# A change to a kernel

A Trainium2 kernel in raw Bass. Each change is traced through the code before it is run; then its result is given, and at the end why.

## The inputs

From the reference program:

~~~python
kernel_name = 'mk_decoder_postln_d4_seqx_r8_f91a09'
~~~

The reference program's inputs, by name, type and shape:

~~~text
x: float32 [16, 128, 256]
ctx_2048: float32 [16, 128, 256]
mask_BxS2_bk0: bool [16, 128]
L0_attn_Wq: float32 [256, 256]
L0_attn_Wk: float32 [256, 256]
L0_attn_Wv: float32 [256, 256]
L0_attn_Wo: float32 [256, 256]
L0_ffn_router_w: float32 [256, 16]
L0_ffn_router_b: float32 [16]
L0_ffn_expert_w: float32 [256, 256]
L0_ffn_expert_b: float32 [256]
L1_attn_w_qkvz: float32 [6144, 256]
L1_attn_w_ba: float32 [32, 256]
L1_attn_conv_w: float32 [4096, 4]
L1_attn_dt_bias: float32 [16]
L1_attn_A_log: float32 [16]
L1_attn_norm_weight: float32 [128]
L1_attn_w_out: float32 [256, 2048]
L1_xattn_time_decay: float32 [256]
L1_xattn_time_first: float32 [256]
L1_ffn_gate_w: float32 [16, 256]
L1_ffn_w_gate: float32 [16, 256, 176]
L1_ffn_w_up: float32 [16, 256, 176]
L1_ffn_w_down: float32 [16, 176, 256]
L1_ffn_sw_gate: float32 [256, 352]
L1_ffn_sw_up: float32 [256, 352]
L1_ffn_sw_down: float32 [352, 256]
L2_attn_wq: float32 [2048, 256]
L2_attn_wk: float32 [512, 256]
L2_attn_wv: float32 [512, 256]
L2_attn_wo: float32 [256, 2048]
L2_xattn_W_qkv: float32 [768, 256]
L2_xattn_W_o: float32 [256, 256]
L2_xattn_beta_q: float32 []
L2_xattn_beta_k: float32 []
L2_xattn_gate: float32 []
L2_xattn_log_tau: float32 []
L2_ffn_w_gate_up: float32 [1408, 256]
L2_ffn_w_down: float32 [256, 704]
L3_attn_w_qkv: float32 [256, 768]
L3_attn_b_qkv: float32 [768]
L3_attn_w_out: float32 [256, 256]
L3_attn_b_out: float32 [256]
L3_xattn_Wh: float32 [2, 128, 128]
L3_xattn_wg_w: float32 [256, 256]
L3_xattn_wo_w: float32 [256, 256]
L3_xattn_gn_gamma: float32 [256]
L3_xattn_gn_beta: float32 [256]
L3_ffn_w1: float32 [1024, 256]
L3_ffn_w2: float32 [256, 1024]
~~~

## The kernel

This version passes the check below. Parts that the changes do not touch are left out, as marked.

~~~python
from contextlib import ExitStack
import math
import numpy as np
import concourse.bass as bass
from concourse import mybir
F32 = mybir.dt.float32
BF16 = mybir.dt.bfloat16
U32 = mybir.dt.uint32
I32 = mybir.dt.int32
U8 = mybir.dt.uint8
ALU = mybir.AluOpType
ACT = mybir.ActivationFunctionType
AX = mybir.AxisListType
B, S, D = 16, 128, 256
DC = D // 128
TOK = B * S
GROUP = 4
NEG = -1.0e30
class Shared:
    def __init__(self, nc, ctx, dram):
        self.nc, self.dram = nc, dram
        self.turn_next = True
        def sb(name, shape, dt=F32):
            return ctx.enter_context(nc.sbuf_tensor(name, shape, dt))
        self.x = sb("x_tok", [128, B, D])
        self.xT = sb("x_chan", [128, DC, TOK])
        self.mem = sb("ctx_tok", [128, B, D])
        self.memT = sb("ctx_chan", [128, DC, TOK])
        self.ident = sb("ident", [128, 128])
        self.identb = sb("identb", [128, 128], BF16)
        self.ones = sb("ones", [128, 128])
        self.ahead = {}
        self.stats = sb("ln_stats_buf", [128, B, 6])
        self.moments = sb("ln_moments_buf", [128, B, 2])
# ... lines 35 to 40 stand in the diff
        flat = t[:, at:at + math.prod(shape)]
        if len(shape) == 1:
            return flat
        if len(shape) == 2:
            return flat.rearrange("p (a b) -> p a b", a=shape[0])
        return flat.rearrange("p (a b c) -> p a b c", a=shape[0], b=shape[1])
    if sublayer is layer1_wkv:
        first = ctx.enter_context(g.nc.sbuf_tensor("weights_ahead", [128, 2048], F32))
        g.ahead.update({
            "l1f_gw": part(first, 0, DC, 32), "l1f_consts": part(first, 64, 538), "l1f_swgu": part(first, 602, DC, 2, SHARED),
            "l2x_wq": part(first, 0, DC, D), "l2x_knobs": part(first, 512, 4)})
# ... lines 52 to 57 left out
class Layer:
# ... lines 59 to 68 left out
    def sb(self, name, shape, dt=F32):
        return self.ctx.enter_context(self.nc.sbuf_tensor(f"{self.name}_{name}", shape, dt))
# ... lines 71 to 73 left out
    def sem_set(self, names):
        return {n: self.sem(n) for n in names.split()}
# ... lines 76 to 80 left out
def pe_turn_x(pe, g, ready, turned, turned_out, first=0, stop=None, elsewhere=0):
    nc = g.nc
    for n in range(first, stop or TURNS) if g.turn_next else ():
        c, t0 = n % DC, n // DC * GROUP
# ... lines 85 to 91 left out
def act_turn_x(act, g, turned, turned_out, first=0, stop=None):
    nc = g.nc
    for n in range(first, stop or TURNS) if g.turn_next else ():
        c, t0 = n % DC, n // DC * GROUP
# ... lines 96 to 122 left out
    V = g.nc.vector
# ... lines 124 to 145 left out
HEADS, HD = 16, 16
PAIR = 2
def per_tile(L, name, shape, dt=F32):
# ... lines 149 to 153 left out
def narrow_attention(nc, g, name, rotary):
    HALF_HEADS = HEADS // 2
    RING = 4
    EARLY = 12
    with Layer(nc, name) as L:
# ... lines 159 to 169 left out
        qT = L.sb("qT", [128, 2, 4, 128])
        kT = L.sb("kT", [128, 2, 4, 128])
        vals = L.sb("vals", [128, RING, HEADS, 32])
# ... lines 173 to 175 left out
        oT = L.sb("oT", [128, DC, 128])
# ... lines 177 to 180 left out
        s = L.sem_set("loaded w_loaded wo_loaded xT0_loaded xT1_loaded xT2_loaded xT3_loaded x_loaded ctx_loaded zeroed ones_made mask_made biased qk_proj v_proj qk_out v_out rope_products roped packed qT_out kT_out "
                      "scores filled maxed shifted exped probs_turned probs_out pv wide_out back inverted normed "
                      "o_turned o_out out added ln_stats ln_mean ln_var ln_sqrt ln_inverted ln_out x_turned x_turned_out")
        ps = g.ps
# ... lines 185 to 191 left out
        def _(sp):
            d = g.dram
            def load_channels(n):
                sp.dma_start(g.xT[:, :, n * 512:(n + 1) * 512], d["xT"][n].rearrange("p (c t) -> p c t", c=DC)).then_inc(s[f"xT{n}_loaded"], 16)
            if rotary:
                load_channels(0)
            sp.dma_start(w[:].rearrange("p c n -> p (c n)"), d[f"{name}_w"]).then_inc(s["w_loaded"], 16)
            if rotary:
                sp.dma_start(g.ident[:], d["ident"]).then_inc(s["loaded"], 16)
                sp.dma_start(ropes[:], d["ropes"]).then_inc(s["loaded"], 16)
            else:
                sp.dma_start(bias[:], d["l3a_bias"].broadcast_to([128, 4 * D])).then_inc(s["loaded"], 16)
                sp.dma_start(fill[:], d["causal_fill"]).then_inc(s["loaded"], 16)
            sp.dma_start(maskf[:], d["causal"]).then_inc(s["loaded"], 16)
# ... lines 206 to 209 left out
            if rotary:
                sp.dma_start(g.x[:].rearrange("p b d -> p (b d)"), d["x"]).then_inc(s["x_loaded"], 16)
                sp.dma_start(g.mem[:].rearrange("p b d -> p (b d)"), d["ctx"]).then_inc(s["ctx_loaded"], 16)
                sp.dma_start(g.memT[:].rearrange("p c t -> p (c t)"), d["ctxT"]).then_inc(s["ctx_loaded"], 16)
                sp.wait_ge(s["ctx_loaded"], 32)
        @block.gpsimd
        def _(pool):
            nc.gpsimd.memset(rot[:], 0.0).then_inc(s["zeroed"], 1)
            nc.gpsimd.memset(vals[:], 1.0).then_inc(s["ones_made"], 1)
            if rotary:
                nc.gpsimd.memset(g.ones[:], 1.0).then_inc(s["ones_made"], 1)
            else:
                pool.wait_ge(s["loaded"], 48)
                nc.gpsimd.tensor_tensor(g.x[:], g.x[:], bc(bias[:, 3 * D:], 1, B), ALU.add).then_inc(s["biased"], 1)
        @block.scalar
        def _(act):
# ... lines 226 to 233 left out
            def values_moved(i):
# ... lines 235 to 237 left out
                A(vals[:, i % RING, :, 0:HD], ps[:, 5, 0:D].rearrange("p (h e) -> p h e", h=HEADS), ACT.Copy).then_inc(s["v_out"], 1)
            def packed(i):
                act.wait_ge(s["packed"], i + 1)
                A(qT[:, i % 2], ps[:, 4, :].rearrange("p (q n) -> p q n", n=128), ACT.Copy).then_inc(s["qT_out"], 1)
                A(kT[:, i % 2], ps[:, 5, :].rearrange("p (q n) -> p q n", n=128), ACT.Copy).then_inc(s["kT_out"], 1)
            def exps(i, h):
                act.wait_ge(s["shifted"], 2 * i + h + 1)
                A(heads(probs, h), heads(shifted, h), ACT.Exp, scale=HD ** -0.5).then_inc(s["exped"], 1)
# ... lines 246 to 251 left out
            def output_moved(i):
                act.wait_ge(s["o_turned"], i + 1)
                A(oT[:], ps[:, 7, 0:D].rearrange("p (c n) -> p c n", c=DC), ACT.Copy).then_inc(s["o_out"], 1)
# ... lines 255 to 363 left out
        def _(pe):
            mm_, turn = nc.tensor.matmul, nc.tensor.transpose
# ... lines 366 to 386 left out
            def scores(i):
                pe.wait_ge(s["qT_out"], i + 1)
                pe.wait_ge(s["kT_out"], i + 1)
                if i:
                    pe.wait_ge(s["probs_out"], 2 * i)
                for n in range(4):
                    mm_(ps[:, n, :], g.identb[:], maskb[:].rearrange("p h n -> p (h n)"), start=True, stop=False)
                for q in range(4):
                    for n in range(4):
                        rows = slice(32 * n, 32 * n + 32)
                        mm = mm_(ps[:, n, q * 128:(q + 1) * 128], qT[rows, i % 2, q, :], kT[rows, i % 2, q, :], start=False, stop=q == 3)
                mm.then_inc(s["scores"], 1)
# ... lines 399 to 470 left out
def layer0_cross(nc, g):
    QUADS = B // GROUP
    EARLY = 12
    with Layer(nc, "l0x") as L:
# ... lines 475 to 484 left out
        ps = g.ps
# ... lines 486 to 500 left out
        def _(pe):
            def scores(q):
                for i in range(q * GROUP, (q + 1) * GROUP):
                    for c in range(DC):
                        mm = nc.tensor.matmul(ps[:, 2 + q, i % 4 * 128:(i % 4 + 1) * 128], g.xT[:, c, i * 128:(i + 1) * 128],
                                              g.memT[:, c, i * 128:(i + 1) * 128], start=c == 0, stop=c == 1)
                mm.then_inc(s["scores"], 1)
# ... lines 508 to 602 left out
def layer0_ffn(nc, g):
    SEGS = 8
    LONG = TOK // SEGS
    with Layer(nc, "l0f") as L:
# ... lines 607 to 626 left out
        gate = L.sb("gate", [128, LONG])
# ... lines 628 to 632 left out
        ps = g.ps
# ... lines 634 to 745 left out
            V.tensor_scalar(above[:], score[:], least[:, 0:1], None, ALU.is_gt).then_inc(s["chain"], 1)
            V.tensor_scalar(equal[:], score[:], least[:, 0:1], None, ALU.is_equal).then_inc(s["chain"], 1)
# ... lines 748 to 800 left out
KH, VH = 8, 16
# ... lines 802 to 808 left out
def layer1_delta(nc, g):
    with Layer(nc, "l1a") as L:
# ... lines 811 to 829 left out
        e, aT, att, al, vt, z, go, oT, uw = (L.sb(n, [128, VH, 128]) for n in "e aT att al vt z go oT uw".split())
# ... lines 831 to 837 left out
        blk_mem, y_mem, yT_mem = (nc.dram_tensor(f"l1a_{n}_mem", (8, VH, BLK, BLK), F32, kind="Internal").ap() for n in ("blk", "y", "yT"))
# ... lines 839 to 850 left out
        ps = g.ps
# ... lines 852 to 1191 left out
        def _(act):
# ... lines 1193 to 1221 left out
            def square(i, h):
# ... lines 1223 to 1325 left out
        def _(v):
# ... lines 1327 to 1332 left out
            def convolve(i, first, step):
                for u in range(first, first + 2):
                    if step == 0:
                        v.wait_ge(s["tap"], 4 * i + u + 1)
                    else:
                        v.wait_ge(s["conv_chain"], 8 * i + 2 * first + 2 * (step - 1) + u % 2 + 1)
# ... lines 1339 to 1347 left out
            v.wait_ge(s["loaded"], 16 * 3)
# ... lines 1349 to 1447 left out
            def gate(i, h):
# ... lines 1449 to 1451 left out
            def sum_gated(i, h):
                v.wait_ge(s["gsq"], 2 * i + h + 1)
                V.tensor_reduce(ss[:, HALF * h:HALF * h + HALF], heads(oT, h), AX.X, ALU.add).then_inc(s["gsum"], 1)
# ... lines 1455 to 1515 left out
            v.wait_ge(s["zeroed"], 3)
# ... lines 1517 to 1544 left out
            for h in range(2):
                gate(last, h)
# ... lines 1547 to 1551 left out
                V.reciprocal(now, now).then_inc(s["g_inverted"], 1)
                v.wait_ge(s["g_inverted"], h + 1)
                V.tensor_tensor(heads(go, h), heads(go, h), bc(now, 2, 128), ALU.mult).then_inc(s["normed"], 1)
            apply(0)
# ... lines 1556 to 1561 stand in the diff
        td = L.sb("td", [128, DC])
        decay, gap, fresh, keep, num, den, qv = (L.sb(n, [128, TOK]) for n in "decay gap fresh keep num den qv".split())
        old, new = (L.sb(n, [128, DC, TOK]) for n in "old new".split())
        top, aa, bb = (L.sb(n, [128, TOK + 1]) for n in "top aa bb".split())
# ... lines 1566 to 1572 stand in the diff
        START = -1.0e38
        QUADS = B // GROUP
# ... lines 1575 to 1587 stand in the diff
                sp.dma_start(g.moe_sums[n].rearrange("(t p) n -> p t n", p=128), bc(zero[:], 1, B + 1)).then_inc(s["sums_cleared"], 16)
# ... lines 1589 to 1602 stand in the diff
                else:
                    pe.wait_ge(s["y_made"], 2 + n % QUADS // 2)
                    pe.wait_ge(s["added"], n - QUADS + 1)
                for j in range(GROUP):
# ... lines 1607 to 1611 left out
            pe_turn_x(pe, g, s["ln_out"], s["x_turned"], s["x_turned_out"], first=TURNS // 2, elsewhere=EARLY)
        @block.scalar
        def _(act):
            A = nc.scalar.activation
            def slopes(c):
                act.wait_ge(s["slopes_made"], 1)
# ... lines 1618 to 1626 stand in the diff
                act.wait_ge(s["keep_arg"], c + 1)
                A(keep[:], keep[:], ACT.Exp, scale=-1.0).then_inc(s["keep_made"], 1)
                if c == 0:
                    slopes(1)
                    act.wait_ge(s["knots_made"], 1)
                A(new[:, c], gap[:], ACT.Relu, bias=less[:, c:c + 1], scale=-1.0).then_inc(s["new_arg"], 1)
                A(old[:, c], gap[:], ACT.Relu, bias=tf[:, c:c + 1]).then_inc(s["old_arg"], 1)
                act.wait_ge(s["new_arg"], c + 1)
# ... lines 1635 to 1640 stand in the diff
                    act.wait_ge(s["den_made"], 2 * c + h + 1)
                    A(piece(den, h), piece(den, h), ACT.Ln).then_inc(s["den_ln"], 1)
# ... lines 1643 to 1648 stand in the diff
            act_sqrt(act, g, s, EARLY, B, 2)
            act_turn_x(act, g, s["x_turned"], s["x_turned_out"])
        @block.vector
        def _(v):
            V = nc.vector
            count = [0]
            def link(ins):
                count[0] += 1
                ins.then_inc(s["chain"], 1)
                v.wait_ge(s["chain"], count[0])
            starts = slice(0, TOK, S)
            now = slice(1, TOK + 1)
            def find_gap(c):
                k = g.xT[:, c, :]
                v.wait_ge(s["slopes"], c + 1)
                link(V.memset(decay[:, starts], START))
                V.tensor_tensor_scan(top[:, now], decay[:], k, 0.0, ALU.add, ALU.max).then_inc(s["top_made"], 1)
                v.wait_ge(s["top_made"], c + 1)
                link(V.tensor_tensor(gap[:], k, top[:, 0:TOK], ALU.subtract))
                link(V.memset(gap[:, starts], -START))
            def weights_of_state(c):
                w = td[:, c:c + 1]
                V.tensor_scalar(fresh[:], gap[:], w, 0.0, ALU.subtract, ALU.min).then_inc(s["fresh_arg"], 1)
                V.tensor_scalar(keep[:], gap[:], w, 0.0, ALU.subtract, ALU.max).then_inc(s["keep_arg"], 1)
            def scans(c):
                v.wait_ge(s["fresh_made"], c + 1)
                V.tensor_tensor(fv[:], fresh[:], g.memT[:, c, :], ALU.mult).then_inc(s["fv_made"], 1)
                v.wait_ge(s["keep_made"], c + 1)
# ... lines 1677 to 1686 left out
            v.wait_ge(s["exped"], 1)
            V.tensor_scalar(td[:], td[:], -1.0, None, ALU.mult).then_inc(s["slopes_made"], 1)
            V.tensor_scalar(less[:], tf[:], -1.0, None, ALU.mult).then_inc(s["knots_made"], 1)
# ... lines 1690 to 1695 left out
            v.wait_ge(s["old_made"], 1)
            link(V.tensor_tensor(den[:], old[:, 0], bb[:, 0:TOK], ALU.mult))
            V.tensor_tensor(den[:], den[:], new[:, 0], ALU.add).then_inc(s["den_made"], 2)
            V.tensor_tensor(qv[:], new[:, 0], g.memT[:, 0, :], ALU.mult).then_inc(s["qv_made"], 1)
# ... lines 1700 to 1708 left out
            v.wait_ge(s["old_made"], 2)
# ... lines 1710 to 1713 left out
            V.tensor_tensor(qv[:], new[:, 1], g.memT[:, 1, :], ALU.mult).then_inc(s["qv_made"], 1)
# ... lines 1715 to 1738 left out
def layer1_moe(nc, g):
    QUADS = B // GROUP
    CHUNKS = (128, 128, SHARED - 256)
    SLOT_HI, SLOT_LO = 8, 16
    RING = 8
    EARLY = 12
    BATCH = EXPERTS // 4
    with Layer(nc, "l1f") as L:
# ... lines 1747 to 1765 left out
        before = L.sb("before", [128, EXPERTS, B + 1], BF16)
# ... lines 1767 to 1794 left out
        s = L.sem_set("next_loaded swd_loaded tabled score_padded taken_padded restart_ones restart_made oneb_made zeroed "
# ... lines 1796 to 1800 left out
        w_loaded = [L.sem(f"w{n}_loaded") for n in range(4)]
        fetched = [L.sem(f"fetched{e}") for e in range(EXPERTS)]
        y_loaded = [L.sem(f"y{q}_loaded") for q in range(QUADS)]
        ps = g.ps
        block = L.block()
        @block.sync
        def _(sp):
            d = g.dram
            sp.dma_start(rows_by_tile[:, 0:B, 0:D], g.x[:]).then_inc(s["x_put"], 16)
            sp.wait_ge(s["zeroed"], 1)
            sp.dma_start(rows_in[TOK:TOK + 128, :], zero[:]).then_inc(s["pad_put"], 16)
            for n in range(4):
# ... lines 1813 to 1815 left out
                sp.dma_start(wgu[:, e].rearrange("p e c h n -> p (e c h n)"), d["l1f_wgu"][n]).then_inc(w_loaded[n], 16)
                sp.dma_start(wd1[:, e, :].rearrange("p e n -> p (e n)"), d["l1f_wd1"][n]).then_inc(w_loaded[n], 16)
# ... lines 1818 to 1828 left out
            sp.dma_start(g.ahead["l2a_wk"][:], d["l2a_wk"].rearrange("(c p) (h n) -> p c h n", p=128, h=KV)).then_inc(s["next_loaded"], 16)
            sp.dma_start(g.ahead["l2a_wv"][:], d["l2a_wv"].rearrange("(c p) n -> p c n", p=128)).then_inc(s["next_loaded"], 16)
            sp.dma_start(g.ahead["l2a_wq"][:], d["l2a_wq"].rearrange("(c p) (h n) -> p c h n", p=128, h=16)).then_inc(s["next_loaded"], 16)
            sp.dma_start(g.memT[:].rearrange("p c t -> p (c t)"), d["ctxT"]).then_inc(s["restored"], 16)
            sp.wait_ge(s["next_loaded"], 48)
            sp.wait_ge(s["restored"], 16)
        @block.gpsimd
        def _(pool):
            P = nc.gpsimd
            P.memset(score[:, :, EXPERTS:], 2.0).then_inc(s["score_padded"], 1)
            P.memset(zero[:], 0.0).then_inc(s["zeroed"], 1)
# ... lines 1840 to 1844 left out
            def gather(e):
                P.indirect_dma_start(xe[:, e % RING, :], None, rows_in, bass.IndirectOffsetOnAxis(slot[:, e:e + 1], 0),
                                     bounds_check=TOK + 127, oob_is_err=False).then_inc(fetched[e], 16)
# ... lines 1848 to 1853 left out
            for e in range(EXPERTS):
# ... lines 1855 to 1860 left out
                P.indirect_dma_start(g.moe_sums[e % 2], bass.IndirectOffsetOnAxis(slot[:, e:e + 1], 0), ye[:, e, :], None,
                                     bounds_check=TOK + 127, oob_is_err=True, compute_op=ALU.add).then_inc(summed_up, 16)
# ... lines 1863 to 2145 left out
KV = 4
def layer2_attention(nc, g):
    with Layer(nc, "l2a") as L:
# ... lines 2149 to 2152 left out
        qT = L.sb("qT", [128, HEADS, 128])
        kT = L.sb("kT", [128, KV, 128])
        vals = L.sb("vals", [128, KV, 128])
        ready = L.sb("ready", [128, KV, 128])
        oT = L.sb("oT", [128, HEADS, 128])
# ... lines 2158 to 2166 left out
        ps = g.ps
# ... lines 2168 to 2259 left out
        def _(v):
# ... lines 2261 to 2313 left out
            def weight_rounded(m):
                wt, part, outs, n = matrices[m]
                data = staged[:, 0:chunked(wt, part) * outs].rearrange("p (c m) -> p c m", m=outs)
                into = wt.q1T if part == 1 else wt.q2T
# ... lines 2318 to 2337 left out
        def _(pe):
            mm_, turn = nc.tensor.matmul, nc.tensor.transpose
# ... lines 2340 to 2353 left out
            def scores(i, h):
                pe.wait_ge(s["k_out"], i + 1)
                pe.wait_ge(s["q_out"], i * 2 + (h + 1))
                for q in (2 * h, 2 * h + 1):
                    for k in range(4):
                        mm = mm_(ps[:, q, k * 128:(k + 1) * 128], qT[:, 4 * q + k, :], kT[:, (4 * q + k) // SHARE, :], start=True, stop=True)
                mm.then_inc(s["scores"], 1)
# ... lines 2361 to 2409 left out
def layer2_cross(nc, g):
    GROUPS = ((0, 4), (4, 8), (8, 12), (12, 14), (14, 16))
    QUADS = B // GROUP
    EARLY = 14
    with Layer(nc, "l2x") as L:
# ... lines 2415 to 2418 left out
        qT = L.sb("qT", [128, DC, TOK])
# ... lines 2420 to 2427 left out
        oT = L.sb("oT", [128, B, DC, 128])
        s = L.sem_set("wo_loaded knobs_exp queries q_out coef_made scores sc_out chain maxed exped kept inverted normed "
                      "probs_turned probs_out read o_out out moved ln_stats ln_mean ln_var ln_sqrt ln_out x_turned x_turned_out")
        ps = g.ps
# ... lines 2432 to 2437 left out
        def _(pe):
            for q in range(QUADS):
# ... lines 2440 to 2454 left out
                mm.then_inc(s["scores"], 1)
            pe.wait_ge(s["wo_loaded"], 16)
            pe.wait_ge(s["sc_out"], QUADS)
            for n, (t0, t1) in enumerate(GROUPS):
# ... lines 2459 to 2466 left out
                for k in range(t0 // 2, t1 // 2):
# ... lines 2468 to 2473 left out
                    mm.then_inc(s["read"], 1)
# ... lines 2475 to 2487 left out
        def _(act):
            A = nc.scalar.activation
            def queries_moved(q):
                for m in range(DC):
                    act.wait_ge(s["queries"], q * DC + m + 1)
                    A(qT[:, m, q * 512:(q + 1) * 512], ps[:, (q * DC + m) % 2, :], ACT.Copy).then_inc(s["q_out"], 1)
            def scores_moved(q):
                act.wait_ge(s["scores"], q + 1)
# ... lines 2496 to 2498 left out
            def exps(n):
# ... lines 2500 to 2503 left out
                ins.then_inc(s["exped"], 1)
# ... lines 2505 to 2510 left out
            def attended(n):
# ... lines 2512 to 2514 left out
                for k in range(t0 // 2, t1 // 2):
                    act.wait_ge(s["read"], k + 1)
                    A(oT[:, 2 * k:2 * k + 2, :, :].rearrange("p a c n -> p (a c n)"), ps[:, 5 + k % 2, :], ACT.Copy).then_inc(s["o_out"], 1)
# ... lines 2518 to 2540 left out
        def _(v):
            V = nc.vector
            count = [0]
            def link(ins):
                count[0] += 1
                ins.then_inc(s["chain"], 1)
                v.wait_ge(s["chain"], count[0])
# ... lines 2548 to 2554 left out
            def select(n):
# ... lines 2556 to 2569 left out
                v.wait_ge(s["exped"], n + 1)
# ... lines 2571 to 2601 left out
class Quantised:
    def __init__(self, nc, ctx, name, inner, halves):
        self.name, self.inner, self.up, self.ternary = name, inner, inner * halves, halves == 1
        self.chunks = [min(128, inner - k) for k in range(0, inner, 128)]
        def sb(part, shape, dt=F32):
            return ctx.enter_context(nc.sbuf_tensor(f"{name}_{part}", shape, dt))
# ... lines 2608 to 2611 left out
        self.spread = [nc.dram_tensor(f"{name}_spread{n}", (2, m), F32, kind="Internal").ap() for n, m in ((1, self.up), (2, D))]
# ... lines 2613 to 2616 left out
def quantised_ffn(nc, g, wt):
# ... lines 2618 to 2620 left out
    QUADS = B // GROUP
    EARLY = 12
    with Layer(nc, wt.name) as L:
# ... lines 2624 to 2637 left out
        s = L.sem_set("next_loaded const chain x_scaled xq_done xq_turned xqT_done up gu_done act_done h_product h_max h_scale h_inverse "
# ... lines 2639 to 2647 left out
        @block.sync
        def _(sp):
            if g.turn_next:
                d = g.dram
# ... lines 2652 to 2658 stand in the diff
                    sp.dma_start(g.out[t0:t1].rearrange("b s d -> s b d"), g.x[:, t0:t1, :]).then_inc(s["stored"], 16)
                sp.wait_ge(s["stored"], 64)
        @block.gpsimd
        def _(pool):
# ... lines 2663 to 2766 left out
        def _(v):
            V = nc.vector
            count = [0]
            def link(ins):
                count[0] += 1
                ins.then_inc(s["chain"], 1)
                v.wait_ge(s["chain"], count[0])
# ... lines 2774 to 2843 left out
RH = 2
def layer3_attention(nc, g):
    HALF_HEADS = HEADS // 2
    RING = 4
    QUADS = B // GROUP
    EARLY = 12
    TILES = 4
    with Layer(nc, "l3a") as L:
# ... lines 2852 to 2858 left out
        qT = [L.sb(f"qT{n}", [128, 2, GROUP * S]) for n in range(2)]
        kT = [L.sb(f"kT{n}", [128, 2, 2, GROUP * S]) for n in range(2)]
        vals = L.sb("vals", [128, RING, HEADS, 32])
# ... lines 2862 to 2864 left out
        oT = L.sb("oT", [128, DC, 128])
# ... lines 2866 to 2869 left out
        s = L.sem_set("loaded wo_loaded shifts_made ones_made mask_made biased qk_proj qk_out v_proj v_out "
                      "scores filled maxed shifted exped probs_turned probs_out pv wide_out back inverted normed "
                      "o_turned o_out out added ln_stats ln_mean ln_var ln_sqrt ln_inverted ln_out x_turned x_turned_out")
        ps = g.ps
# ... lines 2874 to 2882 left out
        def _(sp):
            d = g.dram
            sp.dma_start(bias[:], d["l3a_bias"].broadcast_to([128, 2 * D])).then_inc(s["loaded"], 16)
            sp.dma_start(fill[:], d["causal_fill"]).then_inc(s["loaded"], 16)
            sp.dma_start(maskf[:], d["causal"]).then_inc(s["loaded"], 16)
# ... lines 2888 to 2895 left out
        def _(act):
            A = nc.scalar.activation
            def qk_moved(n):
                act.wait_ge(s["qk_proj"], n + 1)
                now, m = n // TILES % 2, n % TILES // 2
                if n % 2 == 0:
                    A(qT[now][:, m, :], ps[:, qk_bank(n), :], ACT.Identity, bias=shifts[:, m:m + 1]).then_inc(s["qk_out"], 1)
# ... lines 2903 to 2907 left out
            def exps(i, h):
                act.wait_ge(s["shifted"], 2 * i + h + 1)
                A(heads(probs, h), heads(shifted, h), ACT.Exp, scale=HD ** -0.5).then_inc(s["exped"], 1)
# ... lines 2911 to 2916 left out
            def output_moved(i):
                act.wait_ge(s["o_turned"], i + 1)
                A(oT[:], ps[:, 7, 0:D].rearrange("p (c n) -> p c n", c=DC), ACT.Copy).then_inc(s["o_out"], 1)
# ... lines 2920 to 2951 left out
        def _(v):
# ... lines 2953 to 2968 left out
            def fill_future(i, h):
                v.wait_ge(s["scores"], i + 1)
# ... lines 2971 to 2991 left out
            v.wait_ge(s["loaded"], 48)
# ... lines 2993 to 2996 left out
            for i in range(B):
                if i:
                    v.wait_ge(s["exped"], 2 * i)
# ... lines 3000 to 3020 left out
        def _(pe):
            mm_, turn = nc.tensor.matmul, nc.tensor.transpose
# ... lines 3023 to 3039 left out
            def scores(i):
                if i % GROUP == 0:
                    pe.wait_ge(s["qk_out"], (i // GROUP + 1) * TILES)
                if i:
                    pe.wait_ge(s["filled"], 2 * i)
                qt, kt = qT[i // GROUP % 2], kT[i // GROUP % 2]
                now = slice(i % GROUP * 128, (i % GROUP + 1) * 128)
                for n in range(4):
                    mm_(ps[:, n, :], g.identb[:], maskb[:].rearrange("p h n -> p (h n)"), start=True, stop=False)
                for q in range(4):
                    for n in range(4):
                        rows = slice(32 * n, 32 * n + 32)
                        mm = mm_(ps[:, n, q * 128:(q + 1) * 128], qt[rows, q // 2, now], kt[rows, q // 2, q % 2, now], start=False, stop=q == 3)
                mm.then_inc(s["scores"], 1)
            def turn_probs(i, n):
                pe.wait_ge(s["exped"], 2 * i + n // 2 + 1)
# ... lines 3056 to 3092 left out
            for n in range(TILES):
                project_qk(n)
                if n == 1:
                    pe.wait_ge(s["loaded"], 48)
# ... lines 3097 to 3100 left out
            for i in range(B):
# ... lines 3102 to 3119 left out
                if i + 1 < B:
                    scores(i + 1)
# ... lines 3122 to 3129 left out
            turn_output(B - 1)
            output(B - 1)
            pe_turn_x(pe, g, s["ln_out"], s["x_turned"], s["x_turned_out"])
def layer3_retention(nc, g):
# ... lines 3134 to 3164 stand in the diff
            for n, name in enumerate(("l3x_gamma", "l3x_beta")):
                sp.dma_start(gb[:, n, :], d[name].broadcast_to([128, D])).then_inc(s["gb_loaded"], 16)
        @block.gpsimd
        def _(pool):
            P = nc.gpsimd
            pool.wait_ge(s["gb_loaded"], 32)
            for q in range(QUADS):
                quad = gates[:, q * GROUP:(q + 1) * GROUP, :]
                pool.wait_ge(s["gate_out"], 2 * q + 2)
                if q >= 2:
                    pool.wait_ge(s["centred"], q - 1)
                P.tensor_tensor(slopes[q % 2][:], quad, bc(gb[:, 0, :], 1, GROUP), ALU.mult).then_inc(s["sloped"], 1)
                pool.wait_ge(s["sloped"], q + 1)
                P.tensor_tensor(quad, quad, bc(gb[:, 1, :], 1, GROUP), ALU.mult).then_inc(s["offset"], 1)
# ... lines 3179 to 3202 stand in the diff
                    for i in (2 * n, 2 * n + 1):
                        for c in range(DC):
                            mm = mm_(ps[:, 2 + n % 2, i % 2 * D:(i % 2 + 1) * D], g.xT[:, c, i * 128:(i + 1) * 128], wg[:, c, :], start=c == 0, stop=c == 1)
                    mm.then_inc(s["gate"], 1)
            def attend(q):
                if q == 0:
                    pe.wait_ge(s["chain"], 4)
                for h in range(RH):
                    if q:
                        pe.wait_ge(s["read_out"], RH * (q - 1) + h + 1)
                    mm_(ps[:, h, :], att[:, h, :], vals[:, h, q * GROUP:(q + 1) * GROUP, :].rearrange("p b n -> p (b n)"),
                        start=True, stop=True).then_inc(s["read"], 1)
# ... lines 3215 to 3224 left out
            def output(q):
                for n in (2 * q, 2 * q + 1):
                    pe.wait_ge(s["o_turned_out"], n + 1)
                    if n >= 2:
                        pe.wait_ge(s["added"], 2 * n - 2)
                    for i in (2 * n, 2 * n + 1):
# ... lines 3231 to 3245 stand in the diff
            gate(1)
            attend(1)
            gate(2)
            attend(2)
            gate(3)
# ... lines 3251 to 3256 left out
        def _(act):
            A = nc.scalar.activation
            def gate_kept(q):
                for n in (2 * q, 2 * q + 1):
                    act.wait_ge(s["gate"], n + 1)
                    A(gates[:, 2 * n:2 * n + 2, :].rearrange("p t n -> p (t n)"), ps[:, 2 + n % 2, :], ACT.Relu).then_inc(s["gate_out"], 1)
            def attended(q):
                for h in range(RH):
                    act.wait_ge(s["read"], RH * q + h + 1)
                    A(o[:, q * GROUP:(q + 1) * GROUP, h * 128:(h + 1) * 128], ps[:, h, :].rearrange("p (b n) -> p b n", b=GROUP),
                      ACT.Copy).then_inc(s["read_out"], 1)
            def group_sqrt(q):
                act.wait_ge(s["gn_var"], q + 1)
                A(rstd[:, q * GROUP:(q + 1) * GROUP], rstd[:, q * GROUP:(q + 1) * GROUP], ACT.Sqrt).then_inc(s["gn_sqrt"], 1)
            def turned(q):
# ... lines 3272 to 3280 stand in the diff
            gate_kept(1)
            attended(1)
            group_sqrt(0)
            gate_kept(2)
# ... lines 3285 to 3300 left out
        def _(v):
            V = nc.vector
            count = [0]
            def link(ins):
                count[0] += 1
                ins.then_inc(s["chain"], 1)
                v.wait_ge(s["chain"], count[0])
            def group_stats(q):
                t0, t1 = q * GROUP, (q + 1) * GROUP
                v.wait_ge(s["read_out"], RH * (q + 1))
# ... lines 3311 to 3319 left out
            def group_gated(q):
# ... lines 3321 to 3323 left out
                v.wait_ge(s["sloped"], q + 1)
                for t in range(t0, t1):
                    ins = V.scalar_tensor_tensor(o[:, t, :], o[:, t, :], g.moments[:, t, 0:1], slopes[q % 2][:, t - t0, :], ALU.subtract, ALU.mult)
# ... lines 3327 to 3329 left out
                v.wait_ge(s["offset"], q + 1)
# ... lines 3331 to 3344 left out
            def normalise(t0, t1, part):
                v.wait_ge(s["ln_sqrt"], part)
                V.reciprocal(g.rstd[:, t0:t1], g.rstd[:, t0:t1]).then_inc(s["ln_inverted"], 1)
                v.wait_ge(s["ln_inverted"], part)
# ... lines 3349 to 3358 stand in the diff
            link(V.tensor_scalar(neg[:], att[:], -1.0, None, ALU.mult))
            link(V.tensor_tensor(att[:], att[:], neg[:], ALU.max))
            link(V.tensor_scalar(att[:], att[:], 1.0, None, ALU.max))
# ... lines 3362 to 3379 left out
def build_decoder(nc, dram, out, sublayers):
# ... lines 3381 to 3429 left out
def layouts(a):
# ... lines 3431 to 3440 left out
    wv = w[:, 2 * D:].reshape(D, HEADS, HD)[:, places].reshape(D, D)
    t["l3a_w"] = by_partition(np.concatenate([w[:, :2 * D], wv], 1))
    t["l3a_wo"] = by_partition(a["L3_attn_w_out"].reshape(HEADS, HD, D)[places].reshape(D, D))
    t["l3a_bias"] = np.concatenate([b[2 * D:].reshape(HEADS, HD)[places].reshape(-1), a["L3_attn_b_out"]]).reshape(1, -1)
    t["l3a_shifts"] = np.concatenate([b[:D].reshape(2, 128).T, b[D:2 * D].reshape(2, 128).T], 1)
    t["mask"] = a["mask_BxS2_bk0"]
    for n in ("L0_ffn_router_b", "L0_ffn_expert_b"):
        t[n] = a[n].reshape(1, -1)
    t["l0f_rw"] = np.pad(a["L0_ffn_router_w"], ((0, 0), (0, 32 - ROUTED)))
    t["L0_ffn_expert_w"] = a["L0_ffn_expert_w"]
    for n in ("L1_xattn_time_first", "L1_xattn_time_decay"):
        t[n] = a[n].reshape(DC, 128).T
    t["l2a_wq"], t["l2a_wk"], t["l2a_wv"], t["l2a_wo"] = (a[f"L2_attn_{n}"].T for n in ("wq", "wk", "wv", "wo"))
    t["l2x_wq"], t["l2x_wo"] = by_partition(a["L2_xattn_W_qkv"][:D].T), by_partition(a["L2_xattn_W_o"].T)
    t["l2x_knobs"] = np.stack([a[f"L2_xattn_{n}"] for n in ("beta_q", "beta_k", "gate", "log_tau")]).reshape(1, 4)
    for name, first, second in (("l2f", "L2_ffn_w_gate_up", "L2_ffn_w_down"), ("l3f", "L3_ffn_w1", "L3_ffn_w2")):
        down = a[second]
        t[f"{name}_w1"], t[f"{name}_w1T"] = a[first].reshape(128, -1), by_partition(a[first].T)
# ... lines 3459 to 3465 stand in the diff
    t["l1a_wp"], t["l1a_wz"] = w[..., :512].reshape(KH, 128, -1), w[..., 512:].reshape(KH, 128, -1)
    ba = a["L1_attn_w_ba"].reshape(KH, 2, 2, D)
    t["l1a_wba"] = np.concatenate([ba[:, 0].reshape(VH, D), ba[:, 1].reshape(VH, D)]).T
    cw = a["L1_attn_conv_w"].reshape(QKV, 128, CONV)
    t["l1a_conv"] = np.concatenate([np.stack([cw[KH:2 * KH], cw[:KH]], 1).reshape(-1, 128, CONV), cw[2 * KH:]]).reshape(-1, CONV)
    t["l1a_dt"], t["l1a_alog"] = a["L1_attn_dt_bias"].reshape(1, VH), a["L1_attn_A_log"].reshape(1, VH)
    t["l1a_nw"] = a["L1_attn_norm_weight"].reshape(128, 1)
    t["l1a_wo"] = a["L1_attn_w_out"].T.reshape(KH, 2, 128, D).transpose(0, 2, 1, 3).reshape(KH, 128, -1)
# ... lines 3474 to 3476 left out
    t["l1f_swd"] = swd.reshape(3, 128, D).transpose(1, 0, 2).reshape(128, -1)
    gu = np.stack([a["L1_ffn_w_gate"], a["L1_ffn_w_up"]], 2).reshape(4, EXPERTS // 4, DC, 128, 2, INNER)
    t["l1f_wgu"] = gu.transpose(0, 3, 1, 2, 4, 5).reshape(4, 128, -1)
    wd = a["L1_ffn_w_down"].reshape(4, EXPERTS // 4, INNER, D).transpose(0, 2, 1, 3)
    t["l1f_wd0"], t["l1f_wd1"] = wd[:, :128].transpose(1, 0, 2, 3).reshape(128, -1), wd[:, 128:].reshape(4, INNER - 128, -1)
    return t
def kernel(**inputs):
# ... lines 3484 to 3488 left out
    arrays, dram = {}, {}
    for name, a in {**layouts(inputs), **shape_constants()}.items():
# ... lines 3491 to 3493 left out
        dram[name] = nc.dram_tensor(f"in_{name}_dram", a.shape, dt, kind="ExternalInput").ap()
# ... lines 3495 to 3498 left out
~~~

## The check

Each version is built for the chip and then run in the instruction-level simulator with its race detector on. The run must end, and the outputs must be finite and agree with the reference within bounds. A version can fail by a data race, a semaphore race, a deadlock, NaN or inf, wrong values, a read of memory that it has not written, or a refusal by the build. The simulator fills memory that was never written with NaN and refuses most reads of bytes that still belong to an earlier tile.

## Change 1, to the kernel above

~~~diff
--- before.py
+++ after.py
@@ -35,6 +35,8 @@
         self.rstd = sb("ln_rstd_buf", [128, B])
         self.scratch = sb("ln_scratch", [128, 1])
         self.moe_sums = [nc.dram_tensor(f"moe_sums{n}", (TOK + 128, D), F32, kind="Internal").ap() for n in range(2)]
+        self.keys_ahead = nc.dram_tensor("l3x_keys_ahead", (128, RH * TOK), F32, kind="Internal").ap()
+        self.vals_ahead = nc.dram_tensor("l3x_vals_ahead", (128, RH * TOK), F32, kind="Internal").ap()
         self.ps = ctx.enter_context(nc.psum_tensor("banks", [128, 8, 512], F32))
 def hold(ctx, g, sublayer):
     def part(t, at, *shape):
@@ -1556,6 +1558,7 @@
             for h in range(2):
                 add(last, h)
             layer_norm(1, True)
+PARCELS = 4
 def layer1_wkv(nc, g):
     with Layer(nc, "l1x") as L:
         tf = L.sb("tf", [128, DC])
@@ -1566,7 +1569,11 @@
         fv = L.sb("fv", [128, TOK])
         less = L.sb("less", [128, DC])
         zero = L.sb("zero", [128, D])
-        s = L.sem_set("loaded next_loaded zeroed sums_cleared wd_loaded exped slopes_made knots_made slopes chain top_made fresh_arg keep_arg new_arg old_arg fresh_made keep_made new_made old_made "
+        wh = L.sb("wh", [128, RH, 128])
+        whT = L.sb("whT", [128, RH, 128])
+        square = L.sb("square", [128, RH, 128])
+        parcel = L.sb("parcel", [128, PARCELS, 512])
+        s = L.sem_set("wh_loaded squared square_out made parcelled sent0 sent1 sent2 sent3 loaded next_loaded zeroed sums_cleared wd_loaded exped slopes_made knots_made slopes chain top_made fresh_arg keep_arg new_arg old_arg fresh_made keep_made new_made old_made "
                       "fv_made a_scanned b_scanned qv_made num_made den_made den_ln den_inverted y_made y_turned added "
                       "ln_stats ln_mean ln_var ln_sqrt ln_inverted ln_lowered ln_applied ln_out x_turned x_turned_out")
         ps = g.ps
@@ -1575,13 +1582,18 @@
         EARLY = B // 2
         shift = L.sb("shift", [128, B])
         HALF_TOK = TOK // 2
+        SENT = 2 * RH * QUADS
         block = L.block()
+        def ahead_bank(n):
+            return (6, 7, 0, 1)[n % PARCELS]
         def piece(t, h):
             return t[:, h * HALF_TOK:(h + 1) * HALF_TOK]
         @block.sync
         def _(sp):
             sp.dma_start(tf[:], g.dram["L1_xattn_time_first"]).then_inc(s["loaded"], 16)
             sp.dma_start(td[:], g.dram["L1_xattn_time_decay"]).then_inc(s["loaded"], 16)
+            sp.dma_start(wh[:].rearrange("p h n -> p (h n)"), g.dram["l3x_wh"]).then_inc(s["wh_loaded"], 16)
+            sp.dma_start(whT[:].rearrange("p h n -> p (h n)"), g.dram["l3x_whT"]).then_inc(s["wh_loaded"], 16)
             sp.dma_start(g.mem[:].rearrange("p b d -> p (b d)"), g.dram["l1f_wd0"]).then_inc(s["wd_loaded"], 16)
             sp.wait_ge(s["zeroed"], 1)
             for n in range(2):
@@ -1589,14 +1601,37 @@
             sp.dma_start(g.ahead["l1f_gw"][:].rearrange("p c n -> p (c n)"), g.dram["l1f_gw"]).then_inc(s["next_loaded"], 16)
             sp.dma_start(g.ahead["l1f_consts"][:], g.dram["l1f_consts"]).then_inc(s["next_loaded"], 16)
             sp.dma_start(g.ahead["l1f_swgu"][:].rearrange("p c h n -> p (c h n)"), g.dram["l1f_swgu"]).then_inc(s["next_loaded"], 16)
+            for n in range(SENT):
+                into = (g.vals_ahead, g.keys_ahead)[n // (RH * QUADS)]
+                k = n % (RH * QUADS)
+                sp.wait_ge(s["parcelled"], n + 1)
+                sp.dma_start(into[:, k * 512:(k + 1) * 512], parcel[:, n % PARCELS, :]).then_inc(s[f"sent{n % PARCELS}"], 16)
             sp.wait_ge(s["sums_cleared"], 32)
             sp.wait_ge(s["wd_loaded"], 16)
             sp.wait_ge(s["next_loaded"], 48)
+            for n in range(PARCELS):
+                sp.wait_ge(s[f"sent{n}"], 16 * (SENT // PARCELS))
         @block.gpsimd
         def _(pool):
             nc.gpsimd.memset(zero[:], 0.0).then_inc(s["zeroed"], 1)
         @block.tensor
         def _(pe):
+            pe.wait_ge(s["wh_loaded"], 32)
+            for h in range(RH):
+                mm = nc.tensor.matmul(ps[:, 2, h * 128:(h + 1) * 128], whT[:, h, :], whT[:, h, :], start=True, stop=True)
+            mm.then_inc(s["squared"], 1)
+            for n in range(SENT):
+                h, q = n // QUADS % RH, n % QUADS
+                if n >= PARCELS:
+                    pe.wait_ge(s["parcelled"], n - PARCELS + 1)
+                if n < RH * QUADS:
+                    for j in range(GROUP):
+                        t = q * GROUP + j
+                        mm = nc.tensor.matmul(ps[:, ahead_bank(n), j * 128:(j + 1) * 128], g.memT[:, h, t * 128:(t + 1) * 128], wh[:, h, :], start=True, stop=True)
+                else:
+                    pe.wait_ge(s["square_out"], 1)
+                    mm = nc.tensor.matmul(ps[:, ahead_bank(n), :], square[:, h, :], g.memT[:, h, q * 512:(q + 1) * 512], start=True, stop=True)
+                mm.then_inc(s["made"], 1)
             for n in range(DC * QUADS):
                 if n < QUADS:
                     pe.wait_ge(s["y_made"], 1)
@@ -1618,9 +1653,18 @@
                 if c:
                     act.wait_ge(s["top_made"], c)
                 A(decay[:], g.xT[:, c, :], ACT.Identity, scale=0.0, bias=td[:, c:c + 1]).then_inc(s["slopes"], 1)
+            def parcels(first, stop):
+                for n in range(first, stop):
+                    act.wait_ge(s["made"], n + 1)
+                    if n >= PARCELS:
+                        act.wait_ge(s[f"sent{n % PARCELS}"], 16 * (n // PARCELS))
+                    A(parcel[:, n % PARCELS, :], ps[:, ahead_bank(n), :], ACT.Copy).then_inc(s["parcelled"], 1)
             act.wait_ge(s["loaded"], 32)
             A(td[:], td[:], ACT.Exp).then_inc(s["exped"], 1)
             slopes(0)
+            act.wait_ge(s["squared"], 1)
+            A(square[:].rearrange("p h n -> p (h n)"), ps[:, 2, 0:RH * 128], ACT.Copy).then_inc(s["square_out"], 1)
+            parcels(0, 3)
             for c in range(DC):
                 act.wait_ge(s["fresh_arg"], c + 1)
                 A(fresh[:], fresh[:], ACT.Exp).then_inc(s["fresh_made"], 1)
@@ -1635,6 +1679,8 @@
                 A(new[:, c], new[:, c], ACT.Exp, scale=-1.0).then_inc(s["new_made"], 1)
                 act.wait_ge(s["old_arg"], c + 1)
                 A(old[:, c], old[:, c], ACT.Exp, scale=-1.0).then_inc(s["old_made"], 1)
+                if c == 0:
+                    parcels(3, 7)
                 if c:
                     A(g.scratch[:], g.ones[:, 0:1], ACT.Ln)
                 for h in range(2):
@@ -1643,6 +1689,8 @@
                 for h in range(2):
                     act.wait_ge(s["den_ln"], 2 * c + h + 1)
                     A(piece(den, h), piece(den, h), ACT.Exp, scale=-1.0).then_inc(s["den_inverted"], 1)
+                if c == 0:
+                    parcels(7, SENT)
             A(g.scratch[:], g.ones[:, 0:1], ACT.Sqrt)
             act_sqrt(act, g, s, 0, EARLY, 1)
             act_apply(act, g, s, shift, 0, EARLY)
@@ -2652,7 +2700,9 @@
                 sp.dma_start(g.ahead["l3a_w"][:].rearrange("p c n -> p (c n)"), d["l3a_w"]).then_inc(s["next_loaded"], 16)
                 sp.dma_start(g.ahead["l3a_shifts"][:], d["l3a_shifts"]).then_inc(s["next_loaded"], 16)
                 sp.dma_start(g.ahead["head_parity"][:], d["head_parity"]).then_inc(s["next_loaded"], 16)
-                sp.wait_ge(s["next_loaded"], 48)
+                sp.dma_start(g.memT[:].rearrange("p c t -> p (c t)"), g.keys_ahead).then_inc(s["next_loaded"], 16)
+                sp.dma_start(g.mem[:].rearrange("p b d -> p (b d)"), g.vals_ahead).then_inc(s["next_loaded"], 16)
+                sp.wait_ge(s["next_loaded"], 80)
             if not g.turn_next:
                 for t0, t1 in ((0, 4), (4, 8), (8, 12), (12, 16)):
                     sp.wait_ge(s["ln_out"], t1)
@@ -3134,31 +3184,27 @@
     QUADS = B // GROUP
     EARLY = 12
     with Layer(nc, "l3x") as L:
-        wh = L.sb("wh", [128, RH, 128])
         wg = L.sb("wg", [128, DC, D])
         wo = L.sb("wo", [128, DC, D])
         decay = L.sb("decay", [128, RH, 128])
         gb = L.sb("gb", [128, 2, D])
-        qT = L.sb("qT", [128, RH, TOK])
-        kT = L.sb("kT", [128, RH, TOK])
-        vals = L.sb("vals", [128, RH, B, 128])
+        keys = g.memT
+        vals = g.mem[:].rearrange("p b d -> p (b d)").rearrange("p (h b n) -> p h b n", h=RH, b=B)
         att = L.sb("att", [128, RH, 128])
         neg = L.sb("neg", [128, RH, 128])
         o = L.sb("o", [128, B, D])
         gates = g.ahead["l3x_gates"]
         slopes = [g.ahead[f"l3x_slopes{n}"] for n in range(2)]
         rstd = L.sb("rstd", [128, B])
-        oT = qT[:].rearrange("p h (a c n) -> p (h a) c n", c=DC, n=128)
-        s = L.sem_set("wh_loaded w_loaded gb_loaded proj proj_out vals_made vals_out scores chain read read_out gate gate_out sloped offset "
+        oT = L.sb("oT", [128, B, DC, 128])
+        s = L.sem_set("w_loaded gb_loaded scores chain read read_out gate gate_out sloped offset "
                       "gn_stats gn_mean gn_var gn_sqrt gn_inverted centred gated o_turned o_turned_out out added "
                       "ln_stats ln_mean ln_var ln_sqrt ln_inverted ln_out x_turned x_turned_out")
         ps = g.ps
         block = L.block()
-        PROJ = [(dst, src, h, t) for h in range(RH) for dst, src in ((kT, g.memT), (qT, g.xT)) for t in range(QUADS)]
         @block.sync
         def _(sp):
             d = g.dram
-            sp.dma_start(wh[:], d["l3x_wh"].rearrange("h p n -> p h n")).then_inc(s["wh_loaded"], 16)
             sp.dma_start(decay[:], d["retention_decay"]).then_inc(s["w_loaded"], 16)
             sp.dma_start(wg[:], d["l3x_wg"].rearrange("(c p) n -> p c n", p=128)).then_inc(s["w_loaded"], 16)
             sp.dma_start(wo[:], d["l3x_wo"].rearrange("(c p) n -> p c n", p=128)).then_inc(s["w_loaded"], 16)
@@ -3179,24 +3225,14 @@
         @block.tensor
         def _(pe):
             mm_ = nc.tensor.matmul
-            def vals_of(n):
-                h, t0 = n // QUADS, n % QUADS * GROUP
-                if n >= 2:
-                    pe.wait_ge(s["vals_out"], n - 1)
-                for t in range(GROUP):
-                    mm = mm_(ps[:, 2 + n % 2, t * 128:(t + 1) * 128], g.memT[:, h, (t0 + t) * 128:(t0 + t + 1) * 128],
-                             wh[:, h, :], start=True, stop=True)
-                mm.then_inc(s["vals_made"], 1)
             def scores(h):
-                pe.wait_ge(s["proj_out"], (h + 1) * 2 * QUADS)
                 for i in range(B):
-                    mm = mm_(ps[:, 4 + h, 0:128], kT[:, h, i * 128:(i + 1) * 128], qT[:, h, i * 128:(i + 1) * 128],
+                    mm = mm_(ps[:, 4 + h, 0:128], keys[:, h, i * 128:(i + 1) * 128], g.xT[:, h, i * 128:(i + 1) * 128],
                              start=i == 0, stop=i == B - 1)
                 mm.then_inc(s["scores"], 1)
             def gate(q):
                 if q == 0:
                     pe.wait_ge(s["w_loaded"], 48)
-                    pe.wait_ge(s["vals_out"], RH * QUADS)
                 for n in (2 * q, 2 * q + 1):
                     if n >= 2:
                         pe.wait_ge(s["gate_out"], n - 1)
@@ -3231,15 +3267,7 @@
                         for c in range(DC):
                             mm = mm_(ps[:, 4 + n % 2, i % 2 * D:(i % 2 + 1) * D], oT[:, i, c, :], wo[:, c, :], start=c == 0, stop=c == 1)
                     mm.then_inc(s["out"], 1)
-            pe.wait_ge(s["wh_loaded"], 16)
-            for n, (_, src, h, t) in enumerate(PROJ):
-                if n >= 2:
-                    pe.wait_ge(s["proj_out"], n - 1)
-                mm_(ps[:, n % 2, :], wh[:, h, :], src[:, h, t * 512:(t + 1) * 512], start=True, stop=True).then_inc(s["proj"], 1)
-                if n % 2:
-                    vals_of(n // 2)
-                if n == 2 * QUADS + 1:
-                    scores(0)
+            scores(0)
             scores(1)
             gate(0)
             attend(0)
@@ -3272,9 +3300,6 @@
                 for n in (2 * q, 2 * q + 1):
                     act.wait_ge(s["o_turned"], n + 1)
                     A(oT[:, 2 * n:2 * n + 2, :, :].rearrange("p a c n -> p (a c n)"), ps[:, 6 + n % 2, :], ACT.Copy).then_inc(s["o_turned_out"], 1)
-            for n, (dst, _, h, t) in enumerate(PROJ):
-                act.wait_ge(s["proj"], n + 1)
-                A(dst[:, h, t * 512:(t + 1) * 512], ps[:, n % 2, :], ACT.Copy).then_inc(s["proj_out"], 1)
             A(g.scratch[:], g.ones[:, 0:1], ACT.Sqrt)
             gate_kept(0)
             attended(0)
@@ -3349,10 +3374,6 @@
                 for t in range(t0, t1):
                     V.tensor_scalar(g.x[:, t, :], g.x[:, t, :], g.moments[:, t, 0:1], g.rstd[:, t:t + 1],
                                     ALU.subtract, ALU.mult).then_inc(s["ln_out"], 1)
-            for n in range(RH * QUADS):
-                h, t0 = n // QUADS, n % QUADS * GROUP
-                v.wait_ge(s["vals_made"], n + 1)
-                V.tensor_copy(vals[:, h, t0:t0 + GROUP, :], ps[:, 2 + n % 2, :].rearrange("p (b n) -> p b n", b=GROUP)).then_inc(s["vals_out"], 1)
             v.wait_ge(s["w_loaded"], 48)
             v.wait_ge(s["scores"], RH)
             link(V.tensor_tensor(att[:], ps[:, 4:6, 0:128], decay[:], ALU.mult))
@@ -3459,7 +3480,9 @@
         t[f"{name}_w2"] = down.reshape(128, -1)
         padded = np.pad(down.T, ((0, -down.shape[1] % 128), (0, 0)))
         t[f"{name}_w2T"] = padded.reshape(-1, 128, D).transpose(1, 0, 2).reshape(128, -1)
-    t["l3x_wh"], t["l3x_wg"], t["l3x_wo"] = a["L3_xattn_Wh"], a["L3_xattn_wg_w"], a["L3_xattn_wo_w"]
+    wh = a["L3_xattn_Wh"]
+    t["l3x_wh"], t["l3x_whT"] = (w.reshape(128, -1) for w in (wh.transpose(1, 0, 2), wh.transpose(2, 0, 1)))
+    t["l3x_wg"], t["l3x_wo"] = a["L3_xattn_wg_w"], a["L3_xattn_wo_w"]
     t["l3x_gamma"], t["l3x_beta"] = a["L3_xattn_gn_gamma"].reshape(1, D), a["L3_xattn_gn_beta"].reshape(1, D)
     heads = a["L1_attn_w_qkvz"].reshape(KH, 6, 128, D)
     w = heads[:, [1, 0, 2, 3, 4, 5]].reshape(KH, 768, DC, 128).transpose(0, 3, 2, 1)
~~~

### Trace

1. Hunks in order.
   - `Shared`: DRAM `keys_ahead`, `vals_ahead`, (128, 4096) fp32.
   - `layer1_wkv`: SBUF `wh`, `whT`, `square`, `parcel`; nine semaphores; SP loads and 16 stores; PE work in banks 2, 6, 7, 0, 1; ACT copies `parcels(0,3)`, `(3,7)`, `(7,16)`.
   - `quantised_ffn`: two loads into `g.memT` and `g.mem`, wait 48 becomes 80.
   - `layer3_retention`: `wh`, `qT`, `kT`, `vals` and the projections removed; `keys` and `vals` are views; `oT` is its own tensor.
   - `layouts`: `l3x_wh` reordered, `l3x_whT` added.

2. Algebra. The old scores were `kT.T @ qT`, with k = WhᵀM and q = WhᵀX, so MᵀWhWhᵀX. The Trainium skill (TensorE: Matmul) says a matmul gives `lhsT.T @ rhs`. `wh.transpose(2, 0, 1)` puts Wh's column index on partitions, so `whT` holds Whᵀ, and `matmul(..., whT[:, h, :], whT[:, h, :])` gives WhWhᵀ. This is symmetric, so `square` as `lhsT` needs no turn: keys = WhWhᵀM. The new scores multiply keysᵀ by `g.xT`, which is the same quantity. `wh.transpose(1, 0, 2)` gives [p, h, n], matching both the SBUF tile and the old rearrange. The values use the same operands as the removed `vals_of`.

3. Layout of the parcels. n=0: h=0, q=0, vals columns 0–511. n=7: h=1, q=3, k=7, columns 3584–4095. n=8: `n // QUADS % RH` = 0, q=0, keys column 0. n=15: h=1, q=3, keys k=7. A vals column is h·2048 + (4q+j)·128 + n, equal to `"p (h b n) -> p h b n"` with b=16. A keys column is h·2048 + t, equal to `memT` as "p (c t)". `g.mem` has 16·256 = 4096 columns. All columns of both DRAM tensors are written.

4. Rings. PE writes bank 6, 7, 0, 1 for n=0..3. At n=4 it waits `parcelled` ≥ 1, the copy out of bank 6; at n=15 it waits ≥ 12, the copy of n=11 in bank 1. ACT at n=4 waits `sent0` ≥ 16; at n=15 `sent3` ≥ 48. Could two stores in flight share one semaphore? Store n+4 needs `parcelled` ≥ n+5, and that copy waited for store n in full. The skill's warning about DMAs sharing a semaphore therefore does not bite. The final wait is 16·(16/4) = 64 for each slot.

5. Is there a cycle? ACT after `slopes(0)` waits `squared`, which needs only `wh_loaded` ≥ 32. `parcels(0,3)` needs made 1..3, free of any other wait. In c=0 ACT then waits on vector products as before. `parcels(3,7)` needs made ≤ 7; PE n=6 needs `parcelled` ≥ 3, already given. The SP needs `zeroed` from gpsimd before it reaches the stores, and that memset waits on nothing. `parcels(7,16)` needs made 8..16, each bound to earlier copies and stores only. PE reaches the y loop after made 16, which can require `parcelled` 12 only. ACT before that needs `den_made` 1 and 2, which the vector gives after `old_made` ≥ 1, emitted before `parcels(3,7)`. `V.tensor_tensor(den[:], den[:], new[:, 0], ALU.add).then_inc(s["den_made"], 2)` precedes any y, so no printed wait closes a ring.

6. Bank 2. Two `start=True` groups write disjoint columns, one instruction each. The second clears only bits, so the first result stays. ACT reads after `squared`. PE waits `square_out` at n=8, before any y transpose, so a later write to bank 2 is ordered.

7. Banks 0, 1, 6, 7 against the y turns. PE has no `parcelled` wait for parcels 12..15 before the y loop. The lines with the y banks are left out. The ring of four implied by `s["added"], n - QUADS + 1` fits in 2..5, the complement of `(6, 7, 0, 1)`; nothing printed shows a clash. The later `pe_turn_x` depends on `ln_out`; the layer norm passes through `act_sqrt`, which stands after all parcels on ACT, an engine the skill calls strict FIFO.

8. Who owns `g.memT` during wkv? `scans` reads it as ctx values and `V.tensor_tensor(qv[:], new[:, 1], g.memT[:, 1, :], ALU.mult)` does so late, so it still holds ctx through c=1's product. PE only reads it. Printed lines show no vector write to it.

9. Space in `layer1_wkv`, bytes per partition.
   - Shared: 4·16384 + 512 + 256 + 512 + 384 + 128 + 64 + 4 = 67396.
   - `weights_ahead`: 8192.
   - Layer: 7·8192 = 57344, `old`/`new` 32768, three of 8196 = 24588, `fv` 8192, `zero` 1024, small ones 8+8+8+64 = 88; together 124004.
   - New: 3·1024 + 8192 = 11264.
   - Total 210856. The Trainium skill (SBUF) gives about 208 KiB usable. This leaves about 2,000 bytes; padding small tiles to 32 bytes costs under 300. It fits, provided no other held tensor is live, and none is printed for this sublayer.

10. Reload. `if g.turn_next:` runs it in l2f and not in the last layer, whose else-branch stores `g.out`. The stores were waited for in wkv, so DRAM is complete. `l1f_wd0` in `g.mem` is consumed in `layer1_moe`; the restored `ctxT` is used by l2x, before l2f. Five loads add 80, which is what is waited. Does anything in l2f or l3a use these tiles meanwhile? l3a's printed tiles are its own or in `g.ahead`; `hold` is partly left out, but its printed branch allocates fresh SBUF. No printed use conflicts.

11. `layer3_retention`. Removed `proj_out`, `vals_out`, `vals_made`, `proj` and `wh_loaded` lose their waits and increments together. `scores(0)`, `scores(1)` read `keys` and `g.xT`, complete before the layer, into banks 4 and 5. `gate` starts in banks 2 and 3, formerly shared with `vals_of`, now without other users at that point. `attend(0)` waits `chain` ≥ 4 and uses banks 0 and 1, also free. `oT` [128, 16, 2, 128] takes the slices `oT[:, 2 * n:2 * n + 2, :, :]` and `oT[:, i, c, :]`. Space shrinks: 49 KiB go and 16 KiB come.

12. Weighing. No fault follows from printed lines. The riskiest access is ACT's late read of banks 6, 7, 0, 1; the ring itself is closed by `pe.wait_ge(s["parcelled"], n - PARCELS + 1)`. Second is the reload of `g.memT`/`g.mem`, closed by the wait for 80. The forecast is a pass.

Verdict before the run: it passes the check (chance of passing: 77 in 100).

### Result

The version passed the check. It also gave the right result on a Trainium2 chip.

## Why change 1 passed

A near version failed with a semaphore race:

~~~text
SemaphoreRace: Activation (I-13135) waits for semaphore $105 l1x_sent >= 16, which can be met by SP (I-12910) (incremented it to 16) and also by SP (I-12914) (incremented it to 48): on hardware the wait may pass after either.
~~~

From that version to this one:

~~~diff
--- before.py
+++ after.py
@@ -1574,5 +1574,5 @@
         square = L.sb("square", [128, RH, 128])
         parcel = L.sb("parcel", [128, PARCELS, 512])
-        s = L.sem_set("wh_loaded squared square_out made parcelled sent loaded next_loaded zeroed sums_cleared wd_loaded exped slopes_made knots_made slopes chain top_made fresh_arg keep_arg new_arg old_arg fresh_made keep_made new_made old_made "
+        s = L.sem_set("wh_loaded squared square_out made parcelled sent0 sent1 sent2 sent3 loaded next_loaded zeroed sums_cleared wd_loaded exped slopes_made knots_made slopes chain top_made fresh_arg keep_arg new_arg old_arg fresh_made keep_made new_made old_made "
                       "fv_made a_scanned b_scanned qv_made num_made den_made den_ln den_inverted y_made y_turned added "
                       "ln_stats ln_mean ln_var ln_sqrt ln_inverted ln_lowered ln_applied ln_out x_turned x_turned_out")
@@ -1606,9 +1606,10 @@
                 k = n % (RH * QUADS)
                 sp.wait_ge(s["parcelled"], n + 1)
-                sp.dma_start(into[:, k * 512:(k + 1) * 512], parcel[:, n % PARCELS, :]).then_inc(s["sent"], 16)
+                sp.dma_start(into[:, k * 512:(k + 1) * 512], parcel[:, n % PARCELS, :]).then_inc(s[f"sent{n % PARCELS}"], 16)
             sp.wait_ge(s["sums_cleared"], 32)
             sp.wait_ge(s["wd_loaded"], 16)
             sp.wait_ge(s["next_loaded"], 48)
-            sp.wait_ge(s["sent"], 16 * SENT)
+            for n in range(PARCELS):
+                sp.wait_ge(s[f"sent{n}"], 16 * (SENT // PARCELS))
         @block.gpsimd
         def _(pool):
@@ -1657,5 +1658,5 @@
                     act.wait_ge(s["made"], n + 1)
                     if n >= PARCELS:
-                        act.wait_ge(s["sent"], 16 * (n - PARCELS + 1))
+                        act.wait_ge(s[f"sent{n % PARCELS}"], 16 * (n // PARCELS))
                     A(parcel[:, n % PARCELS, :], ps[:, ahead_bank(n), :], ACT.Copy).then_inc(s["parcelled"], 1)
             act.wait_ge(s["loaded"], 32)
~~~

The easiest place to break is the `parcel` ring, where up to four stores are in flight while ACT refills slots. Each slot has its own semaphore: the store does `.then_inc(s[f"sent{n % PARCELS}"], 16)` and ACT, before refilling, does `act.wait_ge(s[f"sent{n % PARCELS}"], 16 * (n // PARCELS))`. Store n+4 waits `parcelled` ≥ n+5, and that copy has already waited for store n. So one slot never has two stores in flight, and 16, 32 and 48 each mean one known store has landed.

The near version used one `sent` for all stores, with `16 * (n - PARCELS + 1)`. At n=4 ACT waited for 16, while the stores of n=1 to 3 could also be in flight. The message says that the wait for 16 can be met by two different SP increments; these are likely the stores of n=0 and a later one, such as n=2. The Trainium skill (DMA) gives the rule: a DMA's 16 increments come from engines that finish independently, so stores in flight together that share a semaphore can fill each other's count, and each in-flight slot needs its own. ACT could then overwrite a slot still being read; that harm on a chip was not run.

The trace in hindsight. The forecast was right. Step 4 decided it: it asked whether two stores in flight could share a semaphore, and closed this with `parcelled` and the slot's own wait. Its counts hold: 16 at n=4, 48 at n=15, 64 at the end.

Step 7 rested on a guess, "The ring of four implied", since the y banks are left out; steps 8 and 10 also leaned on unprinted readers and writers, and step 9 on unprinted held tensors. Step 9's sums recount: 67396 + 8192 + 124004 + 11264 = 210856, leaving about 2,000 of about 208 KiB.

The pass settles the space doubt and shows no bank conflict or race over `g.memT` and `g.mem` in the checked run; the chip result was right too.

To carry over. When a change streams tiles out through a ring of buffers by DMA, check that each slot has its own completion semaphore and that the slot's next store cannot issue before the previous one was waited for in full.
